# A change to a kernel

A Trainium2 kernel in raw Bass. Each change is traced through the code before it is run; then its result is given, and at the end why.

## The inputs

The reference program's inputs, by name, type and shape:

~~~text
x: float32 [64, 64, 512]
itok_B_0_6: int32 [64]
L0_cond_W: float32 [512, 512]
L0_cond_A: float32 [8, 16, 512]
L0_cond_Bm: float32 [8, 512, 16]
L0_cond_scalings: float32 [8]
L0_ffn_Wsh_up: float32 [2, 512, 256]
L0_ffn_Wsh_down: float32 [2, 256, 512]
L0_ffn_Wrt_up: float32 [16, 512, 256]
L0_ffn_Wrt_down: float32 [16, 256, 512]
L0_ffn_W_router: float32 [512, 16]
~~~

## The kernel

This version passes the check below. Parts that the changes do not touch are left out, as marked.

~~~python
from contextlib import ExitStack
import concourse.bass as bass
from concourse import mybir
F32 = mybir.dt.float32
BF16 = mybir.dt.bfloat16
F16 = mybir.dt.float16
I32 = mybir.dt.int32
U32 = mybir.dt.uint32
ALU = mybir.AluOpType
ACT = mybir.ActivationFunctionType
AX_X = mybir.AxisListType.X
RMAX = bass.bass_isa.ReduceOp.max
P = 128
B, S, H = 64, 64, 512
TOK = B * S
HK = H // P
D = 256
DM = D // P
E_SH, E_RT = 2, 16
K_TOP = 2
# ... lines 21 to 23 left out
CHUNK = 256
NT = CHUNK // P
NB = CHUNK // S
NC = TOK // CHUNK
TT = TOK // P
EM = E_SH * DM
EARLY = 4
LATE = NC - EARLY
NJ = (TOK * K_TOP + E_RT * (P - 1)) // P
# ... lines 33 to 35 left out
WU, WD = HK * D, DM * H
UP_HI, UP_LO, DN_HI, DN_LO = 0, WU, 2 * WU, 2 * WU + WD
WE = 2 * (WU + WD)
SPLITS = 2 * (E_RT + 1)
A_HALF = NC // 2
SCALED = SH_UP, SH_DN, RT_UP, RT_DN, C_EARLY, C_ALL = range(6)
SH_FIRST, SH_REST, ROUTED = range(3)
# ... lines 43 to 47 left out
def adaln_moe_kernel(nc, xT, x_rows, idx, WT, AT, BmT, scal, sh_up, sh_dn, rt_w, w_r, out):
    ctx = ExitStack()
    with ctx:
        def sb(name, shape, dt=F32):
            return ctx.enter_context(nc.sbuf_tensor(name, shape, dt))
        def sem(name):
            return ctx.enter_context(nc.semaphore(name))
        def sems(name, n=2):
            return [sem(f"{name}{s}") for s in range(n)]
        xc_dram = nc.dram_tensor("xc_dram", [TOK, H], F32, kind="Internal").ap()
        xcT_dram = nc.dram_tensor("xcT_dram", [NC, P, HK * CHUNK], F32, kind="Internal").ap()
        s_dram = nc.dram_tensor("s_dram", [TOK, H], F32, kind="Internal").ap()
        r_dram = nc.dram_tensor("r_dram", [NJ * P, H], F32, kind="Internal").ap()
        shw = sb("shw", [P, E_SH, WE], F16)
        rtw = sb("rtw", [P, E_RT + 1, WE], F16)
# ... lines 63 to 65 left out
        condT_in = spare[:, 0:HK * CHUNK]
        xres = spare[:, HK * CHUNK:].rearrange("p (t h) -> p t h", t=NT)
        act_in = [sb(f"act_in{s}", [P, HK, CHUNK]) for s in range(2)]
        rows = [sb(f"rows{s}", [P, NT, H]) for s in range(2)]
        hid = [sb(f"hid{s}", [P, HK, CHUNK]) for s in range(2)]
        xam = [sb(f"xam{s}", [P, CHUNK]) for s in range(2)]
        actT = [v[:].rearrange("p k t -> p (k t)").bitcast(F16).rearrange("p (a k t) -> p a k t", a=2, k=HK) for v in act_in]
        hidT = [v[:].rearrange("p k t -> p (k t)").bitcast(F16).rearrange("p (a k t) -> p a k t", a=2, k=EM) for v in hid]
        tmp = sb("tmp", [P, EM * CHUNK])
# ... lines 75 to 77 left out
        def carve(sizes):
            at, views = 0, []
            for shape, dt in sizes:
                n = 1
                for d in shape:
                    n *= d
                words = n * (4 if dt is F32 else 2) // 4
                v = region[:, at:at + words]
                at += words
                if dt is not F32:
                    v = v.bitcast(dt)
                if len(shape) == 2:
                    v = v.rearrange("p (a b) -> p a b", a=shape[0])
                if len(shape) == 3:
                    v = v.rearrange("p (a b c) -> p a b c", a=shape[0], b=shape[1])
                views.append(v)
            assert at <= HK * H + HK * AR + H + HK * E_RT
            return views
        wt, at_, bmt, wr = carve([((HK, H), F32), ((HK, AR), F32), ((H,), F32), ((HK, E_RT), F32)])
        ex, acc0, acc1, pref, past = carve([((TT, E_RT + 1), F32), ((TT, E_RT), F32), ((TT, E_RT), F32),
                                            ((TT, E_RT), F32), ((NJ, E_RT), BF16)])
        inv_bufs = carve([((GRP, P), BF16), ((GRP, NJ), BF16), ((GRP, 2, NJ), BF16)] * 2)
# ... lines 100 to 106 stand in the diff
        iota_p = sb("iota_p", [P, P], BF16)
        iota_j = sb("iota_j", [P, NJ])
        iota_e = sb("iota_e", [P, E_RT])
        tile_no = sb("tile_no", [P, TT])
        part_i = sb("part_i", [P, 1], I32)
# ... lines 112 to 123 left out
        gate = sb("gate", [P, K_TOP, TT])
# ... lines 125 to 133 left out
        pos = sb("pos", [P, K_TOP, TT], I32)
# ... lines 135 to 143 left out
        c_chunk = sb("c_chunk", [P, NC])
        largest = sb("largest", [P, len(SCALED)])
        largest_all = sb("largest_all", [P, len(SCALED)])
        expo = sb("expo", [P, len(SCALED)], I32)
        neg_expo = sb("neg_expo", [P, len(SCALED)], I32)
        scale = sb("scale", [P, len(SCALED)], I32)
        unscale = sb("unscale", [P, len(SCALED)], I32)
        un_up, to_mid, un_dn = sb("un_up", [P, 3]), sb("to_mid", [P, 3]), sb("un_dn", [P, 3])
# ... lines 152 to 158 stand in the diff
        UP, DOWN = bank[1:3], bank[3:5]
        R_XT, R_UP, R_MT, R_DN = [bank[0], bank[5]], bank[6:8], bank[1:3], bank[3:5]
        w_cond, w_shared = sem("w_cond"), sem("w_shared")
        w_loaded = sems("w_loaded", 4)
# ... lines 163 to 171 stand in the diff
        act_loaded, act_used = sems("act_loaded"), sem("act_used")
        xa_ready, xam_ready = sem("xa_ready"), sem("xam_ready")
        cond_ready, rows_ready = sem("cond_ready"), sem("rows_ready")
        xpose_ready, condT_ready = sem("xpose_ready"), sem("condT_ready")
        rows_stored, condT_stored = sems("rows_stored"), sems("condT_stored")
        logit_ready, logit_copied, best_ready = sem("logit_ready"), sem("logit_copied"), sem("best_ready")
        place_found, top_ready = sem("place_found"), sem("top_ready")
        onehot_ready, prefix_ready = sem("onehot_ready"), sem("prefix_ready")
        shifted_ready, exp_ready = sem("shifted_ready"), sem("exp_ready")
        place_ready, place_used, sorted_ready = sem("place_ready"), sem("place_used"), sem("sorted_ready")
        up_ready, gelu_ready = sem("up_ready"), sem("gelu_ready")
        down_ready, shared_ready = sem("down_ready"), sem("shared_ready")
        x_loaded, sum_ready = sem("x_loaded"), sem("sum_ready")
        idx_first, idx_ready = sem("idx_first"), sem("idx_ready")
        xg_loaded = sems("xg_loaded")
        xgT_psum, xgT_ready = sem("xgT_psum"), sem("xgT_ready")
        r_up_ready, r_gelu_ready = sem("r_up_ready"), sem("r_gelu_ready")
# ... lines 189 to 197 stand in the diff
        def chunk_rows(dram, c):
            return dram[bass.ds(c * CHUNK, CHUNK), :].rearrange("(t p) h -> p t h", p=P)
        def chunk_T(dram, c):
# ... lines 201 to 224 stand in the diff
                sp.dma_start(dst, src).then_inc(w_cond, 16)
            sp.dma_start(sc_col[:], scal).then_inc(w_cond, 16)
            sp.dma_start(idx_b[:], idx.partition_broadcast(P)).then_inc(w_cond, 16)
            for c in range(2):
                sp.dma_start(flat(act_in[c][:]), chunk_T(xT, c)).then_inc(act_loaded[c], 16)
# ... lines 230 to 233 left out
            def cond_chunk(i, s, more):
                c = 2 * i + s
                if more:
                    sp.wait_ge(act_used, c + 1)
                    sp.dma_start(flat(act_in[s][:]), chunk_T(xT, c + 2)).then_inc(act_loaded[s], 16)
                sp.wait_ge(rows_ready, NT * c + NT)
                sp.dma_start(chunk_rows(xc_dram, c), rows[s][:]).then_inc(rows_stored[s], 16)
                sp.wait_ge(condT_ready, NT * c + NT)
                sp.dma_start(chunk_T(xcT_dram, c), flat(hid[s][:])).then_inc(condT_stored[s], 16)
            with sp.Fori(0, E_RT // 4 - 1) as i:
                for s in range(2):
                    cond_chunk(i, s, True)
                    sp.wait_ge(w_split, 2)
                    for r in (2 * s, 2 * s + 1):
                        n = 4 * i + r
                        sp.wait_ge(lot_max_ready, n + 1)
                        sp.dma_start(arrived(n + 5), rt_w[:, bass.ds(n + 4, 1), :].rearrange("p a n -> p (a n)")).then_inc(w_loaded[r], 16)
# ... lines 251 to 317 stand in the diff
                nc.gpsimd.iota(dst, [[1, n]], base=0, channel_multiplier=0,
                               allow_small_or_imprecise_dtypes=True).then_inc(iotas, 1)
            nc.gpsimd.iota(part_i[:], [[0, 1]], base=0, channel_multiplier=1).then_inc(iotas, 1)
# ... lines 321 to 332 left out
            def reduce_max(n, a, b):
                pool.wait_ge(largest_ready, n)
                nc.gpsimd.partition_all_reduce(largest_all[:, a:b], largest[:, a:b], P, RMAX).then_inc(reduced, 1)
            reduce_max(1, SH_UP, RT_UP)
            reduce_max(2, RT_UP, C_ALL)
            def add_x(i, s):
                c = 2 * i + s
# ... lines 340 to 356 stand in the diff
            def gather(i, s, first):
                j = 2 * i + s
                copied = idx_first if first else idx_ready
                if not first:
                    pool.wait_ge(xgT_psum, j - 1)
                nc.gpsimd.tensor_copy(slot_idx[s][:], tok[:, bass.ds(j, 1)]).then_inc(copied, 1)
                pool.wait_ge(sorted_ready, 1)
                pool.wait_ge(copied, j + 1 if first else j - 1)
                nc.gpsimd.indirect_dma_start(
                    out=xg[s], out_offset=None, in_=xc_dram,
                    in_offset=bass.IndirectOffsetOnAxis(ap=slot_idx[s][:].bitcast(U32), axis=0),
# ... lines 368 to 402 stand in the diff
                nc.scalar.activation(dst, src, ACT.Copy, scale=col(scale, n).bitcast(F32)).then_inc(w_half, 1)
            def high_routed(e):
                act.wait_ge(w_split, 2 * e + 1)
# ... lines 406 to 415 stand in the diff
                    act.wait_ge(rows_stored[s], 16 * i)
                    act.wait_ge(c_chunk_ready, c - 1)
# ... lines 418 to 472 stand in the diff
            def r_high(j, s):
                act.wait_ge(xgT_psum, j + 1)
                nc.scalar.activation(xgT[s][:, 0], R_XT[s][:].rearrange("p (k t) -> p k t", k=HK), ACT.Copy,
                                     scale=col(scale, C_ALL).bitcast(F32)).then_inc(xgT_half, 1)
            def r_rows(j, i, s, first=False):
                if not first:
                    act.wait_ge(rrow_stored[s], 16 * i)
                act.wait_ge(r_dn_ready, j + 1)
                nc.scalar.activation(rrow[s], R_DN[s][:], ACT.Copy, scale=col(un_dn, ROUTED)).then_inc(rrow_ready, 1)
# ... lines 482 to 494 left out
                r_gelu(2 * i + 2, 0)
                r_high(2 * i + 3, 1)
                r_rows(2 * i + 1, i, 1)
# ... lines 498 to 515 stand in the diff
            def link(ins):
                steps[0] += 1
# ... lines 518 to 525 left out
            def mask_xa(c, s):
                dve.wait_ge(xa_ready, c + 1)
                nc.vector.tensor_tensor(
                    xam[s][:].rearrange("p (b t) -> p b t", b=NB), XA[:, 0:CHUNK].rearrange("p (b t) -> p b t", b=NB),
                    mask[:, bass.ds(c * NB, NB)].unsqueeze(2).to_broadcast([P, NB, S]), ALU.mult,
                ).then_inc(xam_ready, 1)
            def cond_T(c, i, s, first=False):
                if not first:
                    dve.wait_ge(condT_stored[s], 16 * i)
                for t in range(NT):
                    dve.wait_ge(xpose_ready, NT * c + t + 1)
                    nc.vector.tensor_copy(hid[s][:, :, t * P:(t + 1) * P],
                                          XPOSE[t][:].rearrange("p (k t) -> p k t", k=HK)).then_inc(condT_ready, 1)
            def top(c, s):
                dve.wait_ge(logit_ready, c + 1)
                nc.vector.tensor_copy(lg_c[s][:], LOGIT[:, 0:NT * E_RT].rearrange("p (t e) -> p t e", t=NT)).then_inc(logit_copied, 1)
                dve.wait_ge(logit_copied, c + 1)
                nc.vector.tensor_copy(lg[:, bass.ds(c * NT, NT), :], lg_c[s][:])
                for t in range(NT):
                    nc.vector.max(best_c[s][:, t, :], lg_c[s][:, t, :]).then_inc(best_ready, 1)
                dve.wait_ge(best_ready, c * NT + NT)
                nc.vector.tensor_copy(best[:, bass.ds(c * NT, NT), :], best_c[s][:, :, 0:K_TOP])
                for t in range(NT):
                    nc.vector.max_index(best_i_c[s][:, t, :], best_c[s][:, t, :], lg_c[s][:, t, :]).then_inc(place_found, 1)
                dve.wait_ge(place_found, c * NT + NT)
                nc.vector.tensor_copy(chosen[:, :, bass.ds(c * NT, NT)],
                                      best_i_c[s][:, :, 0:K_TOP].rearrange("p t r -> p r t")).then_inc(top_ready, 1)
            def row_max(c, s):
# ... lines 554 to 560 stand in the diff
                    nc.vector.tensor_reduce(lot_max[:, :, bass.ds(e, 1)].rearrange("p u a -> p (u a)"),
                                            arrived(e + 1).rearrange("p (u n) -> p u n", u=2), AX_X, ALU.max,
                                            apply_absolute_value=True).then_inc(lot_max_ready, 1)
            def scales(n, a, b):
                dve.wait_ge(reduced, n)
                link(nc.vector.tensor_scalar(expo[:, a:b], largest_all[:, a:b].bitcast(I32), 255 * EXP_ONE, None, ALU.bitwise_and))
                link(nc.vector.tensor_scalar(neg_expo[:, a:b], expo[:, a:b], float(30 * EXP_ONE), -1.0, ALU.max, ALU.mult))
                link(nc.vector.tensor_scalar(unscale[:, a:b], neg_expo[:, a:b], -1.0, float(-TOP * EXP_ONE), ALU.mult, ALU.add))
                nc.vector.tensor_scalar(scale[:, a:b], neg_expo[:, a:b], float((TOP + 2 * BIAS) * EXP_ONE), None,
                                        ALU.add).then_inc(scale_ready, 1)
            def result_scales(n, c, up, dn):
                link(nc.vector.tensor_tensor(col(un_up, n), col(unscale, c).bitcast(F32), col(unscale, up).bitcast(F32), ALU.mult))
                nc.vector.tensor_scalar(col(to_mid, n).bitcast(I32), col(un_up, n).bitcast(I32), -1.0,
                                        float((2 * BIAS - HEAD) * EXP_ONE), ALU.mult, ALU.add)
                nc.vector.scalar_tensor_tensor(col(un_dn, n), col(un_up, n), float(1 << HEAD), col(unscale, dn).bitcast(F32),
                                               ALU.mult, ALU.mult).then_inc(un_ready, 1)
            def low(dst, src, n, hi, half):
                dve.wait_ge(w_half, half)
                nc.vector.scalar_tensor_tensor(dst, src, col(scale, n).bitcast(F32), hi, ALU.mult, ALU.subtract).then_inc(w_split, 1)
            def low_routed(e):
                def part(at):
# ... lines 582 to 639 stand in the diff
                                    ALU.subtract).then_inc(shifted_ready, 1)
            for r in range(K_TOP):
# ... lines 642 to 652 stand in the diff
            link(nc.vector.tensor_tensor(gate[:, 1, :], gate[:, 0, :], ex[:, :, E_RT], ALU.mult))
            dve.wait_ge(prefix_ready, 1)
            link(nc.vector.tensor_copy(acc0, TOT[:].rearrange("p (t e) -> p t e", t=TT)))
            src, dst, d = acc0, acc1, 1
            while d < TT:
                nc.vector.tensor_copy(dst[:, 0:d, :], src[:, 0:d, :])
                link(nc.vector.tensor_tensor(dst[:, d:, :], src[:, d:, :], src[:, :TT - d, :], ALU.add))
                src, dst, d = dst, src, 2 * d
# ... lines 661 to 678 left out
            for r in range(K_TOP):
                link(nc.vector.tensor_tensor(acc0, oh[r][:], pref, ALU.mult))
                link(nc.vector.tensor_reduce(pos_f[:, r, :], acc0, AX_X, ALU.add))
            link(nc.vector.tensor_copy(pos[:], pos_f[:]))
            link(nc.vector.tensor_scalar(hi_i[:], pos[:], P.bit_length() - 1, None, ALU.logical_shift_right))
# ... lines 684 to 689 stand in the diff
                    dve.wait_ge(place_used, g - 1)
                nc.vector.tensor_tensor(in_part[s], iota_p[:].unsqueeze(1).to_broadcast([P, GRP, P]),
# ... lines 692 to 705 left out
            def split_midT(j, s):
                dve.wait_ge(midT_psum, j + 1)
                src = R_MT[s][:, 0:D].rearrange("p (m t) -> p m t", m=DM)
                nc.vector.tensor_scalar(midT[s][:, 0], src, col(to_mid, ROUTED), None, ALU.mult).then_inc(midT_half, 1)
                dve.wait_ge(midT_half, j + 1)
                nc.vector.scalar_tensor_tensor(midT[s][:, 1], src, col(to_mid, ROUTED), midT[s][:, 0],
                                               ALU.mult, ALU.subtract).then_inc(midT_ready, 1)
            low_xgT(0, 0)
            with dve.Fori(0, NJ // 2 - 1) as i:
                low_xgT(2 * i + 1, 1)
                split_midT(2 * i, 0)
                low_xgT(2 * i + 2, 0)
                split_midT(2 * i + 1, 1)
# ... lines 719 to 749 stand in the diff
            def cond_products(c, i, s, first=False):
                pe.wait_ge(act_loaded[s], 16 * (i + 1))
                if not first:
                    pe.wait_ge(xam_ready, c)
                for k in range(HK):
                    last = mm(XA[:, 0:CHUNK], at_[:, k, :], act_in[s][:, k, :], start=(k == 0), stop=(k == HK - 1))
                last.then_inc(xa_ready, 1)
                for t in range(NT):
                    if not first:
                        pe.wait_ge(rows_ready, NT * c - NT + t + 1)
                    for k in range(HK):
                        last = mm(COND[t][:], act_in[s][:, k, t * P:(t + 1) * P], wt[:, k, :], start=(k == 0), stop=False)
# ... lines 762 to 766 left out
            def cond_transposes(c, s, first=False):
                for t in range(NT):
# ... lines 769 to 771 left out
                    for k in range(HK):
                        last = nc.tensor.transpose(XPOSE[t][:, k * P:(k + 1) * P], rows[s][:, t, k * P:(k + 1) * P], ident[:])
                    last.then_inc(xpose_ready, 1)
            def router_products(c, s, first=False):
# ... lines 776 to 778 left out
                for t in range(NT):
                    for k in range(HK):
                        last = mm(LOGIT[:, t * E_RT:(t + 1) * E_RT], hid[s][:, k, t * P:(t + 1) * P], wr[:, k, :],
# ... lines 782 to 959 left out
~~~

## The check

Each version is built for the chip and then run in the instruction-level simulator with its race detector on. The run must end, and the outputs must be finite and agree with the reference within bounds. A version can fail by a data race, a semaphore race, a deadlock, NaN or inf, wrong values, a read of memory that it has not written, or a refusal by the build. The simulator fills memory that was never written with NaN and refuses most reads of bytes that still belong to an earlier tile. The race detector takes semaphore waits and drains, with what follows from them, as order. Queue order serves between TensorE's matmuls and transposes, except in the row-tile case below; on another engine it does not order a compute instruction's write after an earlier compute instruction's read, whatever the distance. It also counts as data races, when nothing orders them, two engines on one PSUM bank and 32-partition quadrant, reads included; two matmuls from different row tiles of one tiling mode into one bank and quadrant; and two Pool instructions in which different Q7 cores both read or both write the same 16 partitions, the cores being counted from each operand's start partition. A wait on an engine's compute instruction covers its earlier compute instructions. Most reads of SBUF or PSUM bytes last written under another tensor's name are refused, padding included.

## Change 1, to the kernel above

~~~diff
--- before.py
+++ after.py
@@ -100,7 +100,13 @@
         in_part, in_tile, in_val = inv_bufs[0::3], inv_bufs[1::3], inv_bufs[2::3]
         routed_bufs = carve([((H,), F32), ((2, HK, P), F16), ((H,), F32)] * 2)
         xg, xgT, rrow = routed_bufs[0::3], routed_bufs[1::3], routed_bufs[2::3]
-        c_s, c_r0, c_r1 = carve([((H,), F32)] * 6)[0::3], carve([((H,), F32)] * 6)[1::3], carve([((H,), F32)] * 6)[2::3]
+        late = rtw[:].rearrange("p e n -> p (e n)").bitcast(F32)
+        assert (NC + 3 * K_TOP) * NT * H <= E_RT * WE // 2
+        def sum_rows(c, n=1):
+            return late[:, bass.ds(c * NT * H, n * NT * H)].rearrange("p (t h) -> p t h", h=H)
+        def routed_row(slot, r, t):
+            at = ((NC + slot * K_TOP + r) * NT + t) * H
+            return late[:, at:at + H]
         ident = sb("ident", [P, P])
         lower = sb("lower", [P, P], BF16)
         ones = sb("ones", [P, P], BF16)
@@ -152,7 +158,7 @@
         def col(v, n):
             return v[:, n:n + 1]
         slot_idx = [sb(f"slot_idx{s}", [P, 1], I32) for s in range(2)]
-        row_idx = [sb(f"row_idx{s}", [P, K_TOP], I32) for s in range(2)]
+        row_idx = [sb(f"row_idx{s}", [P, K_TOP, NT], I32) for s in range(3)]
         bank = [ctx.enter_context(nc.psum_tensor(f"bank{i}", [P, 512], F32)) for i in range(8)]
         XA, COND, XPOSE, LOGIT = bank[0], bank[1:3], bank[3:5], bank[5]
         PRE, TOT, INV = bank[6], bank[7], bank[0]
@@ -163,9 +169,8 @@
         lot_max_ready, largest_ready, reduced, scale_ready, un_ready = (
             sem("lot_max_ready"), sem("largest_ready"), sem("reduced"), sem("scale_ready"), sem("un_ready"))
         w_half, w_split, c_chunk_ready = sem("w_half"), sem("w_split"), sem("c_chunk_ready")
-        condT_loaded, condT_scaled, condT_half, actT_ready = (
-            sem("condT_loaded"), sem("condT_scaled"), sem("condT_half"), sem("actT_ready"))
-        gelu_scaled, hid_half, hid_ready = sem("gelu_scaled"), sem("hid_half"), sem("hid_ready")
+        condT_loaded, condT_half, actT_ready = sem("condT_loaded"), sem("condT_half"), sem("actT_ready")
+        hid_half, hid_ready = sem("hid_half"), sem("hid_ready")
         xgT_half, midT_half = sem("xgT_half"), sem("midT_half")
         iotas, masks, consts = sem("iotas"), sem("masks"), sem("consts")
         v_step = sem("v_step")
@@ -189,9 +194,12 @@
         midT_psum, midT_ready = sem("midT_psum"), sem("midT_ready")
         r_dn_ready, rrow_ready = sem("r_dn_ready"), sem("rrow_ready")
         rrow_stored = sems("rrow_stored")
-        c_idx_first, c_idx_ready = sem("c_idx_first"), sem("c_idx_ready")
-        c_s_loaded, c_r_loaded = sems("c_s_loaded"), sems("c_r_loaded")
-        c_half, c_ready, c_stored = sem("c_half"), sem("c_ready"), sems("c_stored")
+        c_idx_first, c_idx_ready, e_idx_first, e_idx_ready = (
+            sem("c_idx_first"), sem("c_idx_ready"), sem("e_idx_first"), sem("e_idx_ready"))
+        y_loaded, e_loaded, c_r_loaded = sems("y_loaded"), sem("e_loaded"), sems("c_r_loaded", 3)
+        half_weighed, weighed, e_half_weighed, e_weighed = (
+            sem("half_weighed"), sem("weighed"), sem("e_half_weighed"), sem("e_weighed"))
+        out_stored, e_stored = sem("out_stored"), sem("e_stored")
         block = ctx.enter_context(nc.Block())
         def flat(ap):
             return ap.rearrange("p k t -> p (k t)")
@@ -201,24 +209,10 @@
             return dram[bass.ds(c, 1)].rearrange("a p n -> p (a n)")
         def tile_rows(dram, n):
             return dram[bass.ds(n * P, P), :]
-        def parts(eng, prog, hi, lo, src, half, n, done):
-            eng.tensor_copy(hi, src).then_inc(half, 1)
-            prog.wait_ge(half, n)
-            eng.tensor_tensor(lo, src, hi, ALU.subtract).then_inc(done, 1)
-        def condT_of(first):
+        def condT_of(first=False):
             return tmp[:] if first else condT_in
-        def split_condT(eng, prog, c, s, first=False):
-            prog.wait_ge(condT_scaled, c + 1)
-            if not first:
-                prog.wait_ge(up_ready, EM * c - EM)
-            parts(eng, prog, actT[s][:, 0], actT[s][:, 1], condT_of(isinstance(c, int) and c == 0).rearrange("p (k t) -> p k t", k=HK),
-                  condT_half, c + 1, actT_ready)
-        def split_hid(eng, prog, c, s, first=False):
-            prog.wait_ge(gelu_scaled, c + 1)
-            if not first:
-                prog.wait_ge(down_ready, NT * c - NT)
-            parts(eng, prog, hidT[s][:, 0], hidT[s][:, 1], tmp[:].rearrange("p (k t) -> p k t", k=EM),
-                  hid_half, c + 1, hid_ready)
+        def by_block(v):
+            return v.rearrange("p (k t) -> p k t", k=HK)
         @block.sync
         def _(sp):
             for dst, src in ((at_, AT), (wt, WT), (bmt, BmT), (wr, w_r)):
@@ -251,67 +245,66 @@
             with sp.Fori(E_RT // 4 - 1, A_HALF - 1) as i:
                 for s in range(2):
                     cond_chunk(i, s, True)
-            sp.wait_ge(condT_stored[0], 16)
-            sp.dma_start(condT_of(True), chunk_T(xcT_dram, 0)).then_inc(condT_loaded, 16)
-            for s in range(2):
-                cond_chunk(A_HALF - 1, s, False)
-            def load_condT(c):
-                sp.dma_start(condT_in, chunk_T(xcT_dram, c)).then_inc(condT_loaded, 16)
+            def load_condT(c, first=False):
+                sp.dma_start(condT_of(first), chunk_T(xcT_dram, c)).then_inc(condT_loaded, 16)
             def load_x(c):
                 sp.dma_start(xres, chunk_rows(x_rows, c)).then_inc(x_loaded, 16)
+            sp.wait_ge(condT_stored[0], 16)
+            load_condT(0, first=True)
+            cond_chunk(A_HALF - 1, 0, False)
             sp.wait_ge(w_split, SPLITS)
-            for s in range(2):
-                sp.wait_ge(condT_stored[s], 16 * A_HALF)
-            sp.wait_ge(condT_scaled, 1)
+            sp.wait_ge(condT_half, 1)
+            sp.wait_ge(condT_stored[1], 16)
             load_condT(1)
             load_x(0)
-            def shared_chunk(i, s, ahead=2):
-                c = 2 * i + s
-                if ahead == 2:
-                    sp.wait_ge(actT_ready, c + 2)
-                    load_condT(c + 2)
+            cond_chunk(A_HALF - 1, 1, False)
+            for s in range(2):
+                sp.wait_ge(condT_stored[s], 16 * A_HALF)
+            def next_condT(c):
+                sp.wait_ge(actT_ready, c + 2)
+                load_condT(c + 2)
+            for c in range(EARLY):
+                next_condT(c)
                 sp.wait_ge(sum_ready, c + 1)
-                sp.dma_start(chunk_rows(s_dram, c), rows[s][:]).then_inc(rows_stored[s], 16)
-                if ahead:
+                sp.dma_start(chunk_rows(s_dram, c), rows[c % 2][:]).then_inc(rows_stored[c % 2], 16)
+                if c + 1 < EARLY:
                     load_x(c + 1)
-            for c in range(EARLY):
-                shared_chunk(c // 2, c % 2)
             with sp.Fori(0, NJ // 2) as i:
                 for s in range(2):
                     j = 2 * i + s
                     sp.wait_ge(rrow_ready, j + 1)
                     sp.dma_start(tile_rows(r_dram, j), rrow[s]).then_inc(rrow_stored[s], 16)
-            def sum_loads(k, first=False):
-                for s in range(2):
-                    n = 2 * k + s
-                    if not first:
-                        sp.wait_ge(c_stored[s], 16 * k)
-                    sp.dma_start(c_s[s], tile_rows(s_dram, n)).then_inc(c_s_loaded[s], 16)
-            def sum_stores(k):
-                for s in range(2):
-                    n = 2 * k + s
-                    sp.wait_ge(c_ready, n + 1)
-                    sp.dma_start(tile_rows(out, n), c_s[s]).then_inc(c_stored[s], 16)
-            def late_chunk(i, s, ahead=2, first=False):
-                k = 2 * i + s - EARLY
-                sp.wait_ge(rows_stored[s], 16 * (A_HALF + i - EARLY // 2 + 1))
-                sum_loads(k, first)
-                shared_chunk(i, s, ahead)
-                sum_stores(k)
-            sp.wait_ge(xgT_psum, NJ)
-            for s in range(2):
-                late_chunk(EARLY // 2, s, first=(s == 0))
+            def load_y(c, s):
+                sp.dma_start(sum_rows(c), chunk_rows(x_rows, c)).then_inc(y_loaded[s], 16)
+            def late_loads(i, s):
+                next_condT(2 * i + s)
+                sp.wait_ge(y_loaded[s], 16 * (i - EARLY // 2 + 1))
+                load_y(2 * i + s + 2, s)
+            def store_sums(i, s):
+                c = 2 * i + s
+                sp.wait_ge(shared_ready, NT * c + NT)
+                sp.dma_start(chunk_rows(out, c), sum_rows(c)).then_inc(out_stored, 16)
+            sp.wait_ge(r_dn_ready, NJ)
+            for s in range(2):
+                load_y(EARLY + s, s)
+            for s in range(2):
+                late_loads(EARLY // 2, s)
+            for s in range(2):
+                sp.wait_ge(rows_stored[s], 16 * (A_HALF + EARLY // 2))
+            sp.dma_start(sum_rows(0, EARLY), s_dram[0:EARLY * CHUNK, :].rearrange("(t p) h -> p t h", p=P)).then_inc(e_loaded, 16)
+            for s in range(2):
+                store_sums(EARLY // 2, s)
             with sp.Fori(EARLY // 2 + 1, A_HALF - 1) as i:
                 for s in range(2):
-                    late_chunk(i, s)
-            for s in range(2):
-                late_chunk(A_HALF - 1, s, 1 - s)
-            for k in range(LATE, NC):
-                sp.wait_ge(rows_stored[k % 2], 16 * (A_HALF + k // 2 + 1))
-                sum_loads(k)
-                sum_stores(k)
-            for s in range(2):
-                sp.wait_ge(c_stored[s], 16 * NC)
+                    late_loads(i, s)
+                    store_sums(i, s)
+                k = i - (EARLY // 2 + 1)
+                sp.wait_ge(e_weighed, k + 1)
+                sp.dma_start(chunk_rows(out, k), sum_rows(k)).then_inc(e_stored, 16)
+            for s in range(2):
+                store_sums(A_HALF - 1, s)
+            sp.wait_ge(out_stored, 16 * LATE)
+            sp.wait_ge(e_stored, 16 * EARLY)
         @block.gpsimd
         def _(pool):
             def iota(dst, n):
@@ -340,17 +333,22 @@
                 pool.wait_ge(shared_ready, NT * c + NT)
                 pool.wait_ge(x_loaded, 16 * (c + 1))
                 nc.gpsimd.tensor_tensor(rows[s][:], rows[s][:], xres, ALU.add).then_inc(sum_ready, 1)
-            for c in range(EARLY + 2):
-                if c < 2:
-                    pool.wait_ge(act_used, NC - 1 + c)
-                if c <= EARLY:
-                    split_condT(nc.gpsimd, pool, c, c % 2, first=c < 2)
-                if c == 1:
-                    reduce_max(3, C_ALL, C_ALL + 1)
-                if 1 <= c <= EARLY:
-                    split_hid(nc.gpsimd, pool, c - 1, (c - 1) % 2, first=c < 3)
-                if c >= 2:
-                    add_x((c - 2) // 2, c % 2)
+            def low_condT(c):
+                pool.wait_ge(condT_half, c + 1)
+                nc.gpsimd.tensor_tensor(actT[c % 2][:, 1], by_block(condT_of(c == 0)), actT[c % 2][:, 0],
+                                        ALU.subtract).then_inc(actT_ready, 1)
+            def low_hid(c):
+                pool.wait_ge(hid_half, c + 1)
+                nc.gpsimd.tensor_tensor(hidT[c % 2][:, 1], by_block(tmp[:]), hidT[c % 2][:, 0],
+                                        ALU.subtract).then_inc(hid_ready, 1)
+            low_condT(0)
+            low_condT(1)
+            reduce_max(3, C_ALL, C_ALL + 1)
+            for c in range(EARLY):
+                low_hid(c)
+                low_condT(c + 2)
+                if c:
+                    add_x((c - 1) // 2, (c - 1) % 2)
             pool.wait_ge(sorted_ready, 1)
             for s in range(2):
                 pool.wait_ge(rows_stored[s], 16 * A_HALF)
@@ -368,35 +366,38 @@
                 ).then_inc(xg_loaded[s], 16)
             for s in range(2):
                 gather(0, s, True)
+            add_x((EARLY - 1) // 2, (EARLY - 1) % 2)
             with pool.Fori(1, NJ // 2) as i:
                 for s in range(2):
                     gather(i, s, False)
-            def gather_back(k, first):
-                copied = c_idx_first if first else c_idx_ready
-                for s in range(2):
-                    n = 2 * k + s
-                    if not first:
-                        pool.wait_ge(c_ready, n - 1)
-                    nc.gpsimd.tensor_copy(row_idx[s][:], pos[:, :, bass.ds(n, 1)].rearrange("p r a -> p (r a)")).then_inc(copied, 1)
-                    pool.wait_ge(sorted_ready, 1)
-                    pool.wait_ge(copied, n + 1 if first else n - 1)
-                    for r, dst in enumerate((c_r0, c_r1)):
+            def gather_back(c, slot, copied, n):
+                nc.gpsimd.tensor_copy(row_idx[slot][:], pos[:, :, bass.ds(c * NT, NT)]).then_inc(copied, 1)
+                pool.wait_ge(sorted_ready, 1)
+                pool.wait_ge(copied, n)
+                for r in range(K_TOP):
+                    for t in range(NT):
                         nc.gpsimd.indirect_dma_start(
-                            out=dst[s], out_offset=None, in_=r_dram,
-                            in_offset=bass.IndirectOffsetOnAxis(ap=row_idx[s][:, r:r + 1].bitcast(U32), axis=0),
-                        ).then_inc(c_r_loaded[s], 16)
-            pool.wait_ge(r_up_ready, NJ)
+                            out=routed_row(slot, r, t), out_offset=None, in_=r_dram,
+                            in_offset=bass.IndirectOffsetOnAxis(ap=row_idx[slot][:, r, t:t + 1].bitcast(U32), axis=0),
+                        ).then_inc(c_r_loaded[slot], 16)
+            def gather_late(c, s):
+                pool.wait_ge(weighed, c - EARLY - 1)
+                gather_back(c, s, c_idx_ready, c - EARLY - 1)
+            def gather_early(k):
+                pool.wait_ge(e_weighed, k)
+                gather_back(k, 2, e_idx_ready, k)
+            pool.wait_ge(r_dn_ready, NJ)
             for s in range(2):
                 pool.wait_ge(rrow_stored[s], 16 * (NJ // 2))
             for s in range(2):
-                gather_back(s, s == 0)
-                add_x(EARLY // 2, s)
-            with pool.Fori(EARLY // 2 + 1, A_HALF) as i:
-                for s in range(2):
-                    gather_back(2 * i + s - EARLY, False)
-                    add_x(i, s)
-            for k in range(LATE, NC):
-                gather_back(k, False)
+                gather_back(EARLY + s, s, c_idx_first, s + 1)
+            gather_back(0, 2, e_idx_first, 1)
+            with pool.Fori(EARLY // 2 + 1, A_HALF - 2) as i:
+                for s in range(2):
+                    gather_late(2 * i + s, s)
+                gather_early(i - EARLY // 2)
+            for c in range(NC - 4, NC):
+                gather_late(c, c % 2)
         @block.scalar
         def _(act):
             def high(dst, src, n):
@@ -406,10 +407,17 @@
                 high(rtw[:, bass.ds(e, 1), UP_HI:UP_HI + WU].rearrange("p a n -> p (a n)"), arrived(e + 1)[:, 0:WU], RT_UP)
                 act.wait_ge(w_split, 2 * e + 2)
                 high(rtw[:, bass.ds(e, 1), DN_HI:DN_HI + WD].rearrange("p a n -> p (a n)"), arrived(e + 1)[:, WU:], RT_DN)
-            def scale_condT(c, n=C_ALL):
+            def high_condT(c, s, n=C_ALL, early=False):
                 act.wait_ge(condT_loaded, 16 * (c + 1))
-                v = condT_of(isinstance(c, int) and c == 0)
-                nc.scalar.activation(v, v, ACT.Copy, scale=col(scale, n).bitcast(F32)).then_inc(condT_scaled, 1)
+                if early and c < 2:
+                    act.wait_ge(act_used, NC - 1 + c)
+                else:
+                    act.wait_ge(up_ready, EM * c - EM)
+                src, by = condT_of(early and c == 0), col(scale, n).bitcast(F32)
+                last = nc.scalar.activation(actT[s][:, 0], by_block(src), ACT.Copy, scale=by)
+                if early:
+                    last = nc.scalar.activation(src, src, ACT.Copy, scale=by)
+                last.then_inc(condT_half, 1)
             def cond_rows(i, s, first=False):
                 c = 2 * i + s
                 if not first:
@@ -418,55 +426,64 @@
                 for t in range(NT):
                     act.wait_ge(cond_ready, NT * c + t + 1)
                     nc.scalar.copy(rows[s][:, t, :], COND[t][:]).then_inc(rows_ready, 1)
-            cond_rows(0, 0, first=True)
-            cond_rows(0, 1, first=True)
+            for s in range(2):
+                cond_rows(0, s, first=True)
             act.wait_ge(scale_ready, 1)
             high(shw[:, :, UP_HI:UP_HI + WU], arrived(0).rearrange("p (e n) -> p e n", e=E_SH), SH_UP)
             high(shw[:, :, DN_HI:DN_HI + WD], spare.rearrange("p (e n) -> p e n", e=E_SH), SH_DN)
-            cond_rows(1, 0)
             with act.Fori(1, A_HALF // 2) as i:
-                cond_rows(i, 1)
-                cond_rows(i + 1, 0)
+                for s in range(2):
+                    cond_rows(i, s)
             act.wait_ge(scale_ready, 2)
             with act.Fori(A_HALF // 2, A_HALF - 1) as i:
-                cond_rows(i, 1)
+                for s in range(2):
+                    for n in range(2):
+                        high_routed(4 * i - NC + 2 * s + n)
+                    cond_rows(i, s)
+            for s in range(2):
                 for n in range(2):
-                    high_routed(4 * i - NC + n)
-                cond_rows(i + 1, 0)
-                for n in range(2):
-                    high_routed(4 * i - NC + 2 + n)
-            scale_condT(0, C_EARLY)
-            cond_rows(A_HALF - 1, 1)
-            for n in range(4):
-                high_routed(E_RT - 4 + n)
+                    high_routed(E_RT - 4 + 2 * s + n)
+                if s:
+                    high_condT(0, 0, C_EARLY, early=True)
+                cond_rows(A_HALF - 1, s)
             act.wait_ge(shifted_ready, 1)
             nc.scalar.activation(ex, ex, ACT.Exp).then_inc(exp_ready, 1)
-            def gelus(c, n=SH_REST, first=False):
-                if not first:
+            def gelus(c, s, n=SH_REST, early=False):
+                if early and c == 0:
+                    act.wait_ge(actT_ready, 1)
+                else:
                     act.wait_ge(hid_ready, c)
                 for em in range(EM):
                     act.wait_ge(up_ready, EM * c + em + 1)
                     nc.scalar.activation(tmp[:, em * CHUNK:(em + 1) * CHUNK], UP[em % 2][:, 0:CHUNK], ACT.Gelu,
                                          scale=col(un_up, n)).then_inc(gelu_ready, 1)
+                if early and c < 2:
+                    act.wait_ge(condT_stored[s], 16 * A_HALF)
+                else:
+                    act.wait_ge(down_ready, NT * c - NT)
                 act.wait_ge(gelu_ready, EM * c + EM)
-                nc.scalar.activation(tmp[:], tmp[:], ACT.Copy, scale=col(to_mid, n)).then_inc(gelu_scaled, 1)
-            def shared_rows(i, s, n=SH_REST):
-                c = 2 * i + s
+                last = nc.scalar.activation(hidT[s][:, 0], by_block(tmp[:]), ACT.Copy, scale=col(to_mid, n))
+                if early:
+                    last = nc.scalar.activation(tmp[:], tmp[:], ACT.Copy, scale=col(to_mid, n))
+                last.then_inc(hid_half, 1)
+            def shared_rows(c):
+                i, s, n = c // 2, c % 2, SH_FIRST
                 act.wait_ge(rows_stored[s], 16 * (A_HALF + i))
                 for t in range(NT):
                     act.wait_ge(down_ready, NT * c + t + 1)
                     nc.scalar.activation(rows[s][:, t, :], DOWN[t][:], ACT.Copy, scale=col(un_dn, n)).then_inc(shared_ready, 1)
             act.wait_ge(un_ready, 1)
-            scale_condT(1, C_EARLY)
-            act.wait_ge(actT_ready, 1)
-            gelus(0, SH_FIRST, first=True)
-            for c in range(1, EARLY):
-                if c + 1 == EARLY:
-                    act.wait_ge(un_ready, 3)
-                scale_condT(c + 1, C_EARLY if c + 1 < EARLY else C_ALL)
-                gelus(c, SH_FIRST)
-                shared_rows((c - 1) // 2, (c - 1) % 2, SH_FIRST)
-            shared_rows((EARLY - 1) // 2, (EARLY - 1) % 2, SH_FIRST)
+            high_condT(1, 1, C_EARLY, early=True)
+            act.wait_ge(c_chunk_ready, NC)
+            for c in range(EARLY):
+                gelus(c, c % 2, SH_FIRST, early=True)
+                if c + 2 == EARLY:
+                    act.wait_ge(scale_ready, 3)
+                high_condT(c + 2, c % 2, C_EARLY if c + 2 < EARLY else C_ALL, early=True)
+                if c:
+                    shared_rows(c - 1)
+            shared_rows(EARLY - 1)
+            act.wait_ge(un_ready, 3)
             def r_gelu(j, s):
                 act.wait_ge(r_up_ready, j + 1)
                 nc.scalar.activation(mid[s], R_UP[s][:, 0:D], ACT.Gelu, scale=col(un_up, ROUTED)).then_inc(r_gelu_ready, 1)
@@ -498,18 +515,16 @@
             r_gelu(NJ - 1, 1)
             r_rows(NJ - 2, NJ // 2 - 1, 0)
             r_rows(NJ - 1, NJ // 2 - 1, 1)
-            scale_condT(EARLY + 1)
-            gelus(EARLY)
-            with act.Fori(EARLY // 2, A_HALF - 1) as i:
-                scale_condT(2 * i + 2)
-                gelus(2 * i + 1)
-                shared_rows(i, 0)
-                scale_condT(2 * i + 3)
-                gelus(2 * i + 2)
-                shared_rows(i, 1)
-            gelus(NC - 1)
-            shared_rows(A_HALF - 1, 0)
-            shared_rows(A_HALF - 1, 1)
+            def late_step(c, s):
+                high_condT(c + 2, s)
+                gelus(c + 1, 1 - s)
+            gelus(EARLY, 0)
+            for s in range(2):
+                late_step(EARLY + s, s)
+            with act.Fori(EARLY // 2 + 1, A_HALF - 1) as i:
+                for s in range(2):
+                    late_step(2 * i + s, s)
+            gelus(NC - 1, 1)
         @block.vector
         def _(dve):
             steps = [0]
@@ -554,7 +569,7 @@
                 dve.wait_ge(rows_ready, NT * c + NT)
                 nc.vector.tensor_reduce(c_chunk[:, bass.ds(c, 1)], rows[s][:].rearrange("p t h -> p (t h)"), AX_X, ALU.max,
                                         apply_absolute_value=True).then_inc(c_chunk_ready, 1)
-            def lot_maxima(c, i, s):
+            def lot_maxima(i, s):
                 for r in (2 * s, 2 * s + 1):
                     e = 4 * i + r
                     dve.wait_ge(w_loaded[r], 16 * (i + 1))
@@ -582,58 +597,44 @@
                     return rtw[:, bass.ds(e, 1), at:at + WU].rearrange("p a n -> p (a n)")
                 low(part(UP_LO), arrived(e + 1)[:, 0:WU], RT_UP, part(UP_HI), 2 * e + 3)
                 low(part(DN_LO), arrived(e + 1)[:, WU:], RT_DN, part(DN_HI), 2 * e + 4)
+            def end_chunk(c, i, s, first=False):
+                cond_T(c, i, s, first)
+                top(c, s)
+                row_max(c, s)
+            def search_step(i, s, first=False):
+                mask_xa(2 * i + s, s)
+                lot_maxima(i, s)
+                end_chunk(2 * i + s - 1, i - 1 + s, 1 - s, first)
             mask_xa(0, 0)
             dve.wait_ge(w_shared, 2 * 16)
             nc.vector.tensor_reduce(col(largest, SH_UP), arrived(0), AX_X, ALU.max, apply_absolute_value=True)
             nc.vector.tensor_reduce(col(largest, SH_DN), spare, AX_X, ALU.max,
                                     apply_absolute_value=True).then_inc(largest_ready, 1)
-            mask_xa(1, 1)
-            cond_T(0, 0, 0, first=True)
-            top(0, 0)
-            row_max(0, 0)
+            lot_maxima(0, 0)
+            search_step(0, 1, first=True)
             scales(1, SH_UP, RT_UP)
             low(shw[:, :, UP_LO:UP_LO + WU], arrived(0).rearrange("p (e n) -> p e n", e=E_SH), SH_UP, shw[:, :, UP_HI:UP_HI + WU], 1)
             low(shw[:, :, DN_LO:DN_LO + WD], spare.rearrange("p (e n) -> p e n", e=E_SH), SH_DN, shw[:, :, DN_HI:DN_HI + WD], 2)
-            lot_maxima(0, 0, 0)
-            mask_xa(2, 0)
-            cond_T(1, 0, 1, first=True)
-            top(1, 1)
-            row_max(1, 1)
-            lot_maxima(1, 0, 1)
-            with dve.Fori(1, A_HALF // 2) as i:
-                for s in range(2):
-                    c = 2 * i + s
-                    mask_xa(c + 1, 1 - s)
-                    cond_T(c, i, s)
-                    top(c, s)
-                    row_max(c, s)
-                    lot_maxima(c, i, s)
-            dve.wait_ge(c_chunk_ready, A_HALF)
+            search_step(1, 0, first=True)
+            search_step(1, 1)
+            with dve.Fori(2, A_HALF // 2) as i:
+                for s in range(2):
+                    search_step(i, s)
+            dve.wait_ge(c_chunk_ready, EARLY)
             dve.wait_ge(lot_max_ready, E_RT)
             nc.vector.tensor_reduce(largest[:, RT_UP:RT_DN + 1], lot_max[:], AX_X, ALU.max)
-            nc.vector.tensor_reduce(col(largest, C_EARLY), c_chunk[:, 0:A_HALF], AX_X, ALU.max).then_inc(largest_ready, 1)
+            nc.vector.tensor_reduce(col(largest, C_EARLY), c_chunk[:, 0:EARLY], AX_X, ALU.max).then_inc(largest_ready, 1)
             scales(2, RT_UP, C_ALL)
             result_scales(SH_FIRST, C_EARLY, SH_UP, SH_DN)
-            with dve.Fori(A_HALF // 2, A_HALF - 1) as i:
+            with dve.Fori(A_HALF // 2, A_HALF) as i:
                 for s in range(2):
                     c = 2 * i + s
-                    mask_xa(c + 1, 1 - s)
-                    cond_T(c, i, s)
-                    top(c, s)
-                    row_max(c, s)
+                    mask_xa(c, s)
                     for n in range(2):
                         low_routed(2 * c - NC + n)
-            mask_xa(NC - 1, 1)
-            cond_T(NC - 2, A_HALF - 1, 0)
-            top(NC - 2, 0)
-            row_max(NC - 2, 0)
-            for n in range(2):
-                low_routed(E_RT - 4 + n)
+                    end_chunk(c - 1, i - 1 + s, 1 - s)
             cond_T(NC - 1, A_HALF - 1, 1)
             top(NC - 1, 1)
-            row_max(NC - 1, 1)
-            dve.wait_ge(c_chunk_ready, NC)
-            nc.vector.tensor_reduce(col(largest, C_ALL), c_chunk[:], AX_X, ALU.max).then_inc(largest_ready, 1)
             dve.wait_ge(top_ready, NC)
             nc.vector.tensor_tensor(ex[:, :, 0:E_RT], lg[:], best[:, :, 0:1].to_broadcast([P, TT, E_RT]), ALU.subtract)
             nc.vector.tensor_tensor(ex[:, :, E_RT:E_RT + 1], best[:, :, 1:2], best[:, :, 0:1],
@@ -642,11 +643,9 @@
                 link(nc.vector.tensor_tensor(oh[r][:], iota_e[:].unsqueeze(1).to_broadcast([P, TT, E_RT]),
                                              chosen[:, r, :].unsqueeze(2).to_broadcast([P, TT, E_RT]), ALU.is_equal))
             nc.vector.tensor_tensor(oh_sum[:], oh[0][:], oh[1][:], ALU.add).then_inc(onehot_ready, 1)
-            for n in range(2, 4):
-                low_routed(E_RT - 4 + n)
-            scales(3, C_ALL, C_ALL + 1)
-            result_scales(SH_REST, C_ALL, SH_UP, SH_DN)
-            result_scales(ROUTED, C_ALL, RT_UP, RT_DN)
+            row_max(NC - 1, 1)
+            dve.wait_ge(c_chunk_ready, NC)
+            nc.vector.tensor_reduce(col(largest, C_ALL), c_chunk[:], AX_X, ALU.max).then_inc(largest_ready, 1)
             dve.wait_ge(exp_ready, 1)
             link(nc.vector.tensor_reduce(zsum[:], ex[:, :, 0:E_RT], AX_X, ALU.add))
             link(nc.vector.reciprocal(gate[:, 0, :], zsum[:]))
@@ -684,6 +683,9 @@
             link(nc.vector.tensor_scalar(lo_i[:], pos[:], P - 1, None, ALU.bitwise_and))
             link(nc.vector.tensor_copy(hi_f[:], hi_i[:]))
             link(nc.vector.tensor_copy(lo_f[:], lo_i[:]))
+            scales(3, C_ALL, C_ALL + 1)
+            result_scales(SH_REST, C_ALL, SH_UP, SH_DN)
+            result_scales(ROUTED, C_ALL, RT_UP, RT_DN)
             for g in range(NG):
                 s, r, n0 = g % 2, g % K_TOP, g // K_TOP * GRP
                 if g >= 2:
@@ -719,31 +721,59 @@
             low_xgT(NJ - 1, 1)
             split_midT(NJ - 2, 0)
             split_midT(NJ - 1, 1)
-            def sums(k):
-                for s in range(2):
-                    n = 2 * k + s
-                    dve.wait_ge(c_s_loaded[s], 16 * (k + 1))
-                    dve.wait_ge(c_r_loaded[s], K_TOP * 16 * (k + 1))
-                    nc.vector.scalar_tensor_tensor(c_s[s], c_r0[s], gate[:, 0, bass.ds(n, 1)], c_s[s],
-                                                   ALU.mult, ALU.add).then_inc(c_half, 1)
-                    dve.wait_ge(c_half, n + 1)
-                    nc.vector.scalar_tensor_tensor(c_s[s], c_r1[s], gate[:, 1, bass.ds(n, 1)], c_s[s],
-                                                   ALU.mult, ALU.add).then_inc(c_ready, 1)
-            split_condT(nc.vector, dve, EARLY + 1, 1)
-            split_hid(nc.vector, dve, EARLY, 0)
-            sums(0)
-            with dve.Fori(EARLY // 2, A_HALF - 1) as i:
-                c = 2 * i + 1
-                split_condT(nc.vector, dve, c + 1, 0)
-                split_hid(nc.vector, dve, c, 1)
-                sums(c - EARLY)
-                split_condT(nc.vector, dve, c + 2, 1)
-                split_hid(nc.vector, dve, c + 1, 0)
-                sums(c + 1 - EARLY)
-            split_hid(nc.vector, dve, NC - 1, 1)
-            sums(LATE - 1)
-            with dve.Fori(LATE, NC) as k:
-                sums(k)
+            def low_condT(c, s):
+                dve.wait_ge(condT_half, c + 1)
+                nc.vector.scalar_tensor_tensor(actT[s][:, 1], by_block(condT_in), col(scale, C_ALL).bitcast(F32),
+                                               actT[s][:, 0], ALU.mult, ALU.subtract).then_inc(actT_ready, 1)
+            def low_hid(c, s):
+                dve.wait_ge(hid_half, c + 1)
+                nc.vector.scalar_tensor_tensor(hidT[s][:, 1], by_block(tmp[:]), col(to_mid, SH_REST),
+                                               hidT[s][:, 0], ALU.mult, ALU.subtract).then_inc(hid_ready, 1)
+            def weigh(c, slot, m, n, half, done):
+                dve.wait_ge(c_r_loaded[slot], K_TOP * NT * 16 * m)
+                for r, signal in enumerate((half, done)):
+                    if r:
+                        dve.wait_ge(half, NT * n)
+                    for t in range(NT):
+                        y = sum_rows(c)[:, t, :]
+                        last = nc.vector.scalar_tensor_tensor(y, routed_row(slot, r, t), gate[:, r, bass.ds(c * NT + t, 1)], y,
+                                                              ALU.mult, ALU.add)
+                        if not r:
+                            last.then_inc(half, 1)
+                last.then_inc(done, 1)
+            def weigh_late(i, s):
+                m = i - EARLY // 2 + 1
+                dve.wait_ge(y_loaded[s], 16 * m)
+                weigh(2 * i + s, s, m, 2 * i + s - EARLY + 1, half_weighed, weighed)
+            def add_shared(c):
+                dve.wait_ge(weighed, c - EARLY + 1)
+                for t in range(NT):
+                    dve.wait_ge(down_ready, NT * c + t + 1)
+                    y = sum_rows(c)[:, t, :]
+                    nc.vector.scalar_tensor_tensor(y, DOWN[t][:], col(un_dn, SH_REST), y, ALU.mult, ALU.add).then_inc(shared_ready, 1)
+            low_hid(EARLY, 0)
+            for s in range(2):
+                if s:
+                    add_shared(EARLY)
+                low_condT(EARLY + s + 2, s)
+                low_hid(EARLY + s + 1, 1 - s)
+                weigh_late(EARLY // 2, s)
+            dve.wait_ge(e_loaded, 16)
+            with dve.Fori(EARLY // 2 + 1, A_HALF - 1) as i:
+                for s in range(2):
+                    c = 2 * i + s
+                    add_shared(c - 1)
+                    low_condT(c + 2, s)
+                    low_hid(c + 1, 1 - s)
+                    weigh_late(i, s)
+                k = i - (EARLY // 2 + 1)
+                weigh(k, 2, k + 1, k + 1, e_half_weighed, e_weighed)
+            add_shared(NC - 3)
+            low_hid(NC - 1, 1)
+            weigh_late(A_HALF - 1, 0)
+            add_shared(NC - 2)
+            weigh_late(A_HALF - 1, 1)
+            add_shared(NC - 1)
         @block.tensor
         def _(pe):
             mm = nc.tensor.matmul
~~~

### Trace

Step 1. Inventory by hunk.
- Hunk 1 replaces the c_s/c_r0/c_r1 carves with `late`, an F32 view of rtw, plus `sum_rows` and `routed_row`.
- Hunk 2 widens row_idx to [P, K_TOP, NT], three of them.
- Hunks 3 and 4 drop condT_scaled and gelu_scaled; they add y_loaded, e_loaded, half_weighed, weighed, e_half_weighed, e_weighed, out_stored and e_stored.
- Hunk 5 drops the `parts` helpers and adds `by_block`.
- Hunk 6 rewrites the sync tail: condT loads, x rows into rtw, output stores.
- Hunks 7 and 8 change Pool: low_condT, low_hid, moved add_x, gathers into rtw.
- Hunks 9 to 11 change ScalarE: high_condT, gelus writing hidT, reordered loops, no late shared_rows.
- Hunks 12 to 16 change VectorE: search_step order, C_EARLY over EARLY columns, scales(3) moved, low parts, weigh, add_shared.

Step 2. Does `late` fit? rtw has 17*4096 fp16 = 34816 fp32 words. The last routed row is slot 2, r=1, t=1: ((16+5)*2+1)*512 = 22016, ending at 22528. The assert needs 22528 <= 32768. All names resolve to rtw, so DMA writes and VectorE reads share one tensor name. The first overwrite waits `sp.wait_ge(r_dn_ready, NJ)`, and Pool waits the same, so the routed matmuls are past their weights.

Step 3. Sync start of the shared phase. Does the order lock up? Chunk 0 needs condT_stored[0] >= 16, long since reached, and goes into tmp. cond_chunk(14) needs condT_ready 30, from VectorE's cond_T(14). That comes after low_routed(14) and low_routed(15) in trip i=7, s=1. Those need ScalarE's high_routed(14) and (15), which stand before high_condT(0). `w_split >= 34` then follows. condT_half 1 needs condT_loaded 16 and act_used 15, and no line of this chain waits on chunk 15's store. It closes on printed lines; the PE increments of act_used are left out.

Step 4. VectorE search loop. search_step(0,1) does mask_xa(1), lot maxima 2 and 3, then end_chunk(0, 0, 0). search_step(1,0) does chunk 2 and end_chunk(1, 0, 1), first=True. The last step, i=3, s=1, takes mask_xa(7), lots 14 and 15, end_chunk(6, 3, 0), so the condT_stored[0] wait is 48, which is chunks 0, 2, 4. Lots for chunk step k are loaded by sync after cond_chunk(k-2); that needs condT_ready for k-2, and end_chunk(k-2) precedes lot_maxima(k). `w_split >= 2` comes from the two `low` calls between search_step(0,1) and (1,0). No cycle.

Step 5. Scales. C_EARLY now covers chunks 0 to 3. Users: high_condT(0), (1), and (c+2) for c=0,1, thus chunks 0 to 3. Chunks 4 and 5 take C_ALL after `act.wait_ge(scale_ready, 3)` at c=2. scales(3) waits reduced 3, which needs Pool past low_condT(1), which needs condT_half 2. ScalarE reaches high_condT(1) after un_ready 1 and shifted_ready 1, both earlier on VectorE. These counts agree.

Step 6. The new early ScalarE pair. In high_condT with early=True:
`last = nc.scalar.activation(actT[s][:, 0], by_block(src), ACT.Copy, scale=by)`
`if early: last = nc.scalar.activation(src, src, ACT.Copy, scale=by)`
For c=0, src is tmp: the first instruction reads all 1024 columns of tmp, the second writes the same columns. Is there a wait between? None is printed; the only increment, `last.then_inc(condT_half, 1)`, rides on the second. So nothing makes the second's write follow completion of the first's read. The check states that on an engine other than TensorE, queue order does not order a write after an earlier read. The two accesses touch identical bytes in every run. The removed code had an in-place scaling as a single instruction, then a separate engine reading after condT_scaled, so no such pair existed there. The Trainium skill's VectorE page also warns, for VectorE and ScalarE, of a read-after-write between consecutive instructions of an engine with no semaphore between them; it measures read-after-write only. This one does not close.

Step 7. Does it repeat? gelus with early=True has the same shape:
`last = nc.scalar.activation(hidT[s][:, 0], by_block(tmp[:]), ...)` then `activation(tmp[:], tmp[:], ...)`.
The gelu_ready wait stands before both, not between. High parts of chunks 1 to 5 use condT_in in the same way. In trips c=0 to 3 every call repeats it. The late calls have early=False and skip the second instruction; VectorE scales by itself there.

Step 8. Would the values stand if the engine finished in order? Pool subtracts actT high from scaled src, the same residue as before. In late chunks, scalar_tensor_tensor computes src*scale - high, equal in form. Values are not the issue.

Step 9. Late VectorE sums. y chunk 4: load_y(4,0), y_loaded[0] 16, m=1; c_r_loaded[0] wait is 2*2*16 = 64, four gathers. half_weighed wait is NT*n = 2 at n=1, so the r=1 update reads finished r=0 writes. add_shared(4) waits weighed 1. The last chunk, 15: m = 7-2+1 = 6, n = 12, half_weighed 24. Early k=0: e_loaded 16, slot 2, e_idx_first 1; the last, k=3, comes at i=6 (loop 3..6), and four stores give e_stored 64. The sync `shared_ready` wait for c=4 is NT*4+2 = 10, after 8 early increments from ScalarE plus two from VectorE. Counts meet.

Step 10. Gathers. Pool late loop i=3..5 covers chunks 6 to 11 and early gathers 1 to 3; the tail covers 12 to 15. gather_late(6) waits weighed 1 before rewriting slot 0; its c_idx_ready value is 1. gather_early(1) waits e_weighed 1. Slot reuse is ordered.

Step 11. Operand legality. add_shared has one PSUM tensor input, DOWN[t], with y in SBUF, a single PSUM source, which the PSUM page permits. Pool's low_condT has only SBUF operands.

Step 12. Weighing. Slots, counts and reuse of rtw hold on the printed lines. The fault met first is the in-place rescaling of tmp directly after the activation that reads it, in high_condT(0); it does not depend on schedule. The forecast is a report of a data race on ScalarE between that read and that write. The remaining doubt is only in left-out PE lines.

Verdict before the run: it fails with a data race (chance of passing: 13 in 100).

### Result

The version deadlocked.

~~~text
DeadlockException: Deadlock detected!
simulate(): machine quiescent with 53 timeline(s) still parked — deadlock:
  core 0 I-1087: parked on SemWait { wait: SyncWait { sync_type: semaphore, id: 114, ant_name: Some("condT_loaded"), wait_mode: sem_ge_imm, wait_value: Some(64), wait_reg: None }, receive_overhead_ns: 4 }
  core 0 I-2123: parked on SemWait { wait: SyncWait { sync_type: semaphore, id: 148, ant_name: Some("place_used"), wait_mode: sem_ge_imm, wait_value: Some(1), wait_reg: None }, receive_overhead_ns: 7 }
  core 0 I-2834: parked on SemWait { wait: SyncWait { sync_type: semaphore, id: 151, ant_name: Some("gelu_ready"), wait_mode: sem_ge_imm, wait_value: Some(9), wait_reg: None }, receive_overhead_ns: 29 }
[cut]
~~~

## Trying a fix

`condT_loaded` 64 is ScalarE's `high_condT(3)`, the fourth load. In sync's early loop trip 0 issues the third load, then waits `sum_ready` 1; only trip 1 issues the fourth. That sum is Pool's `add_x(0)`, which the change puts after `low_condT(3)`, waiting for `condT_half` 4 from the same `high_condT(3)`; `shared_rows(0)` also stands behind it. `gelu_ready` 9 is likely PE in chunk 2's up products, and `place_used` 1 is VectorE at g=2, likely behind PE. Sync must issue load c+3 before waiting for sum c. Moving only the load keeps the new Pool and ScalarE order. Trips 1 and 2 have the same cycle and are mended too. Separately, steps 6 and 7 name unordered in-place scalings in `high_condT` and `gelus`; each gets a completion wait.

~~~diff
--- before.py
+++ after.py
@@ -172,4 +172,5 @@
         condT_loaded, condT_half, actT_ready = sem("condT_loaded"), sem("condT_half"), sem("actT_ready")
         hid_half, hid_ready = sem("hid_half"), sem("hid_ready")
+        high_read = sem("high_read")
         xgT_half, midT_half = sem("xgT_half"), sem("midT_half")
         iotas, masks, consts = sem("iotas"), sem("masks"), sem("consts")
@@ -264,6 +265,8 @@
                 sp.wait_ge(actT_ready, c + 2)
                 load_condT(c + 2)
+            next_condT(0)
             for c in range(EARLY):
-                next_condT(c)
+                if c + 1 < EARLY:
+                    next_condT(c + 1)
                 sp.wait_ge(sum_ready, c + 1)
                 sp.dma_start(chunk_rows(s_dram, c), rows[c % 2][:]).then_inc(rows_stored[c % 2], 16)
@@ -408,4 +411,9 @@
                 act.wait_ge(w_split, 2 * e + 2)
                 high(rtw[:, bass.ds(e, 1), DN_HI:DN_HI + WD].rearrange("p a n -> p (a n)"), arrived(e + 1)[:, WU:], RT_DN)
+            reads = [0]
+            def after_read(ins):
+                reads[0] += 1
+                ins.then_inc(high_read, 1)
+                act.wait_ge(high_read, reads[0])
             def high_condT(c, s, n=C_ALL, early=False):
                 act.wait_ge(condT_loaded, 16 * (c + 1))
@@ -417,4 +425,5 @@
                 last = nc.scalar.activation(actT[s][:, 0], by_block(src), ACT.Copy, scale=by)
                 if early:
+                    after_read(last)
                     last = nc.scalar.activation(src, src, ACT.Copy, scale=by)
                 last.then_inc(condT_half, 1)
@@ -465,4 +474,5 @@
                 last = nc.scalar.activation(hidT[s][:, 0], by_block(tmp[:]), ACT.Copy, scale=col(to_mid, n))
                 if early:
+                    after_read(last)
                     last = nc.scalar.activation(tmp[:], tmp[:], ACT.Copy, scale=col(to_mid, n))
                 last.then_inc(hid_half, 1)
~~~

Loads 3, 4 and 5 now precede the waits for sums 1, 2 and 3, while their `actT_ready` waits of 3, 4 and 5 still guard `condT_in`. The load total is unchanged. `high_read` is raised and awaited ten times on ScalarE, outside every loop, so its counts match and no cycle arises. The late phase has not run yet; a race there or a wait in the left-out PE lines that conflicts with it is the main risk. Chance of passing: 71 in 100.

The patched version passed the check.

The run confirms that the patch cures the deadlock, though not on a chip, where it was not run. The `high_read` waits were tested only with the load reorder: no run shows that they are needed, though the check as worded asks for such an order. The wait for `place_used` 1 is a printed VectorE line. That it stood behind PE, and that the wait for `gelu_ready` 9 is PE's, were guesses at left-out lines.

## Why change 1 failed

A wait holds everything behind it in its program; the rule comes from the code. Before the change, ScalarE issued `shared_rows(0)` and Pool issued `add_x(0, 0)` before either worked on chunk 3, so a load two chunks ahead was enough. The Trainium skill's page on debugging hangs lists an unsatisfiable set of semaphore waits as a cause, so a chip would hang too (not run).

The trace in hindsight. Step 3 stopped at chunk 0 and the stores around it. No step ran `for c in range(EARLY):` on sync, where `next_condT(c)` precedes the `sum_ready` wait. Step 5 assigned scales to chunks 2 and 3 and did not follow their loads. Step 9 found that late counts meet, but a count that can be reached says nothing of a cycle. Writing trips 0 and 1 of sync, Pool and ScalarE side by side shows it.

The race of steps 6, 7 and 12 was the forecast, and the first run reported a deadlock instead. Step 12 was wrong to name that race as the fault met first, and wrong that the only doubt left lay in left-out PE lines: the cycle runs through printed lines. The patched version put waits into both pairs together with the load reorder, so its pass neither confirms nor refutes the race. The check's wording about a write after an earlier read seems to support the trace, but no run shows such a report. Neither version was run on a chip.

To carry over. When a prefetch load and a wait on a consumer's result share one program, and the change moves that consumer behind later chunks' work on other engines, write the first two trips of all the engines side by side and check that every load which this program issues and the consumer's predecessors need stands before the wait.
